# A change to a kernel

A Trainium2 kernel in raw Bass. Each change is traced through the code before it is run; then its result is given, and at the end why.

## The inputs

From the reference program:

~~~python
kernel_name = 'mk_gps_d2_gnn_r8_1495c2'
~~~

The reference program's inputs, by name, type and shape:

~~~text
x: float32 [6250, 256]
src: int32 [200000]
dst: int32 [200000]
edge_type_8: int32 [200000]
node_type_4: int32 [6250]
L0_gnn_k_linears: float32 [4, 256, 256]
L0_gnn_q_linears: float32 [4, 256, 256]
L0_gnn_v_linears: float32 [4, 256, 256]
L0_gnn_a_linears: float32 [4, 256, 256]
L0_gnn_relation_att: float32 [8, 4, 64, 64]
L0_gnn_relation_msg: float32 [8, 4, 64, 64]
L0_gnn_relation_pri: float32 [8, 4]
L0_gnn_skip: float32 [4]
L0_mix_Wqkv: float32 [1536, 256]
L0_mix_Wout: float32 [256, 512]
L0_mix_bout: float32 [256]
L0_ffn_attention_mask: float32 [8, 1, 1, 512]
L0_ffn_wr: float32 [256, 1]
L0_ffn_br: float32 [1]
L0_ffn_w1: float32 [256, 1024]
L0_ffn_b1: float32 [1024]
L0_ffn_w2: float32 [1024, 256]
L0_ffn_b2: float32 [256]
L1_gnn_W1: float32 [256, 64]
L1_gnn_b1: float32 [64]
L1_gnn_g1: float32 [64]
L1_gnn_be1: float32 [64]
L1_gnn_W2: float32 [64, 2]
L1_gnn_b2: float32 [2]
L1_gnn_g2: float32 [2]
L1_gnn_be2: float32 [2]
L1_gnn_Wd: float32 [2, 256]
L1_gnn_bd: float32 [256]
L1_mix_w_norm1: float32 [256]
L1_mix_w_qkv: float32 [256, 768]
L1_mix_w_out: float32 [256, 256]
L1_mix_b_out: float32 [256]
L1_mix_w_norm2: float32 [256]
L1_ffn_Wr: float32 [256, 8]
L1_ffn_br: float32 [8]
L1_ffn_W1: float32 [8, 256, 256]
L1_ffn_b1: float32 [8, 256]
L1_ffn_g1: float32 [8, 256]
L1_ffn_be1: float32 [8, 256]
L1_ffn_m1: float32 [8, 256]
L1_ffn_v1: float32 [8, 256]
L1_ffn_W2: float32 [8, 256, 256]
L1_ffn_b2: float32 [8, 256]
L1_ffn_g2: float32 [8, 256]
L1_ffn_be2: float32 [8, 256]
L1_ffn_m2: float32 [8, 256]
L1_ffn_v2: float32 [8, 256]
L1_ffn_Wo: float32 [8, 256, 256]
L1_ffn_bo: float32 [8, 256]
~~~

## The kernel

This version passes the check below. Parts that the changes do not touch are left out, as marked.

~~~python
from contextlib import ExitStack
import numpy as np
import concourse.bass as bass
from concourse import mybir
F32 = mybir.dt.float32
I32 = mybir.dt.int32
BF16 = mybir.dt.bfloat16
U32 = mybir.dt.uint32
ALU = mybir.AluOpType
ACT = mybir.ActivationFunctionType
AX = mybir.AxisListType
P = 128
# ... lines 13 to 15 left out
NT = 50
# ... lines 17 to 21 left out
G = 8
# ... lines 23 to 28 left out
CW = C_V + D
NS = 52
FAR = 1 << 20
HOTS = G * P + G * NT
# ... lines 33 to 40 left out
        self.eng, self.sem, self.n, self.base = eng, sem, 0, 0
# ... lines 42 to 63 left out
def wait_count(eng, sem, count):
    if not (isinstance(count, int) and count <= 0):
        eng.wait_ge(sem, count)
# ... lines 67 to 73 left out
def index_tables(nc, sem, bank, c, dram, src, dst, etype, ntype):
    with ExitStack() as ctx:
# ... lines 76 to 127 left out
        ready, gathered, turned, copied, stored = (sem(x) for x in (
# ... lines 129 to 133 left out
        def _(sp):
# ... lines 135 to 165 left out
            sp.wait_ge(copied, RB)
# ... lines 167 to 174 left out
        def _(v):
# ... lines 176 to 184 left out
            ch.done(v.tensor_scalar(node[:], c["iota"][:, 0:NT], fifty[:], None, ALU.add))
# ... lines 186 to 199 left out
            ch.done(v.tensor_scalar(kind_f[:], c["iota"][0:1, 0:NS], first_tile[0:1, 1:2], None, ALU.is_ge))
            ch.link(v.scalar_tensor_tensor(base[:], first_tile[:], float(P), bank[4][:, 0:4], ALU.mult, ALU.add))
            ch.done(v.scalar_tensor_tensor(kind_f[:], c["iota"][0:1, 0:NS], first_tile[0:1, 2:3], kind_f[:], ALU.is_ge, ALU.add))
            ch.link(v.tensor_tensor(rank[:], rank[:], base[:].unsqueeze(2).broadcast_to([P, 4, NT]), ALU.add))
            ch.done(v.scalar_tensor_tensor(kind_f[:], c["iota"][0:1, 0:NS], first_tile[0:1, 3:4], kind_f[:], ALU.is_ge, ALU.add))
# ... lines 205 to 212 left out
            ch.done(v.tensor_tensor(tile_hot, c["iota"][:, 0:NS].unsqueeze(1).broadcast_to([P, NT, NS]),
                                    at_of[:, 1, :].unsqueeze(2).broadcast_to([P, NT, NS]), ALU.is_equal))
            ch.done(v.tensor_tensor(place_hot, c["iota"][:].unsqueeze(1).broadcast_to([P, NT, P]),
# ... lines 216 to 230 left out
            ch.done(v.tensor_scalar(edge_of[:], c["iota"][:, 0:NB - 1].unsqueeze(1).broadcast_to([P, RB, NB - 1]),
# ... lines 232 to 300 left out
            for b in range(RB):
# ... lines 302 to 310 left out
                v.tensor_copy(tile_f[:, 0:1], slot[:]).then_inc(copied, 1)
# ... lines 312 to 328 left out
        def _(t):
# ... lines 330 to 342 left out
            for b in range(RB):
                if b >= 2:
                    t.wait_ge(copied, b - 1)
# ... lines 346 to 348 left out
def constants(nc, sb, sem):
    ident = sb("ident", [P, P])
    iota_i = sb("iota_i", [P, P], I32)
    iota = sb("iota", [P, P])
# ... lines 353 to 359 left out
    with nc.Block() as block:
        @block.gpsimd
        def _(g):
            g.memset(ident[:], 0.0).then_inc(made, 1)
            g.iota(iota_i[:], pattern=[[1, P]], base=0, channel_multiplier=0).then_inc(made, 1)
            g.iota(pcol_i[:], pattern=[[0, 1]], base=0, channel_multiplier=1).then_inc(made, 1)
            g.iota(tile_no_i[:], pattern=[[P, RB]], base=0, channel_multiplier=1).then_inc(made, 1)
# ... lines 367 to 370 left out
        def _(v):
            v.wait_ge(made, 4)
            v.tensor_copy(iota[:], iota_i[:]).then_inc(ready, 1)
# ... lines 374 to 377 left out
    return dict(ident=ident, iota=iota, pcol=pcol, tile_no=tile_no, ones=ones, zero=zero, ready=ready, n=6)
# ... lines 379 to 381 left out
def node_tables(nc, sem, psum, bank, c, dram, x_in, w, wqkv, wout, wmix):
    INNER = MH * DK
    with ExitStack() as ctx:
# ... lines 385 to 612 left out
        def _(a):
# ... lines 614 to 617 left out
            def weights_of(j):
                t_ = a.value_load(kinds[0:1, j:j + 1], min_val=0, max_val=3)
                wait_count(a, kv_made, j - 1)
                a.activation(wsl[:, j % 2], wkv[:, :, bass.ds(t_, 1), :].rearrange("p k t d -> p k (t d)"), ACT.Copy
                             ).then_inc(picked, 1)
            def take_half(j, half):
# ... lines 624 to 629 left out
                a.activation((km, vm)[half][:, j % 2], y, ACT.Copy).then_inc(halves_taken, 1)
# ... lines 631 to 634 left out
            def take_q(j):
# ... lines 636 to 638 left out
                a.activation(q[:, j % 2, :], bank[0][:, D:2 * D], ACT.Copy).then_inc(q_taken, 1)
            def high(j, n):
# ... lines 641 to 644 left out
                a.activation(tab[:, j % 2, :, kind * D + cc * P + DK:kind * D + cc * P + P],
                             bank[3 + n % 2 * 2].rearrange("p (r n) -> p r n", r=R), ACT.Copy).then_inc(high_taken, 1)
# ... lines 647 to 742 left out
PACK = G // 2
BITS = 6
def blocks_of(eng, packed, k):
    word = eng.value_load(packed[0:1, bass.ds(k, 1)], min_val=0, max_val=2 ** (PACK * BITS) - 1)
    return [((word >> (n * BITS)) & (2 ** BITS - 1)).with_bounds(min_val=0, max_val=NB - 1) for n in range(PACK)]
def pack_blocks(v, ch, blocks, packed_f, packed):
    four = blocks[:].rearrange("p (m n) -> p m n", n=PACK)
    ch.link(v.tensor_copy(packed_f[:], four[:, :, PACK - 1]))
    for n in range(PACK - 2, -1, -1):
        ch.link(v.scalar_tensor_tensor(packed_f[:], packed_f[:], float(2 ** BITS), four[:, :, n], ALU.mult, ALU.add))
    ch.link(v.tensor_copy(packed[:], packed_f[:]))
def attention_edges(nc, sem, psum, bank, c, dram):
    CHUNK = 16
    with ExitStack() as ctx:
# ... lines 757 to 773 left out
        step_sums = sbt("step_sums", [P, PACK, CW])
        blocks = step_sums[0:1].rearrange("p m n -> p (m n)")[:, 0:T // 2].bitcast(I32)
        packed_f = step_sums[0:1].rearrange("p m n -> p (m n)")[:, T // 2:T // 2 + T // G]
# ... lines 777 to 793 left out
        def _(sp):
# ... lines 795 to 824 left out
            sp.wait_ge(sum_added, GROUPS * PACK)
# ... lines 826 to 829 left out
        def _(g):
# ... lines 831 to 838 left out
            for i in range(1, ITER):
                for s in range(SLOTS):
                    g.wait_ge(index_ready, i * SLOTS + s + 1)
                    for n in range(G):
                        if n % 2 == 0:
                            g.wait_ge(sum_made, ((i - 1) * SLOTS + s) * PACK + n // 2 + 1)
# ... lines 845 to 847 left out
        def _(v):
            def turn(i, s, scores, rest, adds):
# ... lines 850 to 854 left out
                def add(n):
                    if not adds:
                        return
                    v.wait_ge(sum_copied, ka * PACK + n + 1)
                    if n or not isinstance(ka, int) or ka:
                        v.wait_ge(sum_added, ka * PACK + n)
                    o = acc[:, bass.ds(at[n], 1), :].rearrange("p b n -> p (b n)")
                    v.tensor_tensor(o, o, step_sums[:, n, :], ALU.add).then_inc(sum_added, 1)
# ... lines 863 to 919 left out
        def _(a):
            def copy(i, s):
                k = i * SLOTS + s
                if not isinstance(k, int) or k:
                    a.wait_ge(sum_added, k * PACK)
                    a.wait_ge(carry_stored, k * 16)
                for n in range(PACK):
                    a.wait_ge(sum_made, k * PACK + n + 1)
                    a.activation(step_sums[:, n, :], bank[4 + n % 2][:, 0:CW], ACT.Copy).then_inc(sum_copied, 1)
# ... lines 929 to 933 left out
            def store(i, s):
                k = i * SLOTS + s
                a.wait_ge(sum_copied, k * PACK + PACK)
                a.dma_start(dram["carry"][bass.ds(k * G, G)].rearrange("(m x) n -> x m n", x=2), step_sums[BW:P, :, :]
                            ).then_inc(carry_stored, 16)
            def mark(i, s):
                wait_after(a, scored, i, s)
                a.wait_ge(col_ready, i * SLOTS + s + 1)
                a.activation(kv[:, s, :, KC + C_LAST], col[:, s, 1, :], ACT.Copy).then_inc(marked[s], 1)
                a.activation(kv[:, s, :, KC + C_CNT], c["ones"][:, 0:G], ACT.Copy).then_inc(marked[s], 1)
            def places(i, s):
                k = i * SLOTS + s
                a.wait_ge(col_ready, k + 1)
                wait_count(a, sum_made, k * PACK)
                for n in range(G):
                    a.activation(ohs[:, n, :], c["iota"][:], ACT.Square, bias=col[:, s, 0, n:n + 1], scale=-1.0
# ... lines 950 to 955 left out
            def indices(i, s):
# ... lines 957 to 959 left out
                a.activation(index[:, s, :], in_chunk(k, slice(0, 1)).rearrange("p c g -> p (c g)").bitcast(I32), ACT.Copy
                             ).then_inc(index_ready, 1)
            def columns(i, s):
# ... lines 963 to 966 left out
                a.activation(col[:, s], in_chunk(k, slice(1, 3)), ACT.Copy).then_inc(col_ready, 1)
# ... lines 968 to 977 left out
        def _(t):
# ... lines 979 to 1000 left out
            def total(i, s):
# ... lines 1002 to 1006 left out
                for n in range(G):
                    m = n // 2
                    if n % 2 == 0 and (not isinstance(k, int) or k * PACK + m > 1):
                        t.wait_ge(sum_copied, k * PACK + m - 1)
# ... lines 1011 to 1019 left out
def merge_carried(nc, sem, psum, bank, c, dram):
    with ExitStack() as ctx:
# ... lines 1022 to 1032 left out
        final_p, before = sbt("final_p", [P, 1]), sbt("before", [P, RB])
# ... lines 1034 to 1079 left out
        def _(a):
# ... lines 1081 to 1084 left out
            for b in range(RB):
                a.wait_ge(added, b + 1)
                a.activation(tot[:, b, :], bank[5 + b % 2][:, 0:CW], ACT.Copy).then_inc(kept, 1)
# ... lines 1088 to 1172 left out
def after_attention(nc, sem, psum, bank, c, wmix, w, dram, x_out, dinv):
    with ExitStack() as ctx:
# ... lines 1175 to 1178 left out
        S = 8
# ... lines 1180 to 1238 left out
        def _(a):
            a.wait_ge(w_in, 64)
            a.activation(sg[:], skip[:], ACT.Sigmoid).then_inc(sg_ready, 1)
            for j in range(NS):
                a.wait_ge(turned, j + 1)
                wait_count(a, made, j - S + 1)
                a.activation(aggt[:, j % S].rearrange("p c n -> p (c n)"), bank[j % 4][:, 0:D], ACT.Copy).then_inc(aggt_ready, 1)
# ... lines 1246 to 1315 left out
def layernorm_scores(nc, sem, c, x_dram, base_out, w, score, rs, shift):
    S = 3
    with ExitStack() as ctx:
# ... lines 1319 to 1330 left out
        w_in, eps_ready, iota_made, dve = (sem(f"ls_{n}") for n in ("w_in", "eps", "iota", "dve"))
# ... lines 1332 to 1345 left out
        def _(g):
            g.iota(node_i[:], pattern=[[P, NT]], base=0, channel_multiplier=1).then_inc(iota_made, 1)
# ... lines 1348 to 1397 left out
def routed_ffn(nc, sem, psum, bank, c, w, score, rs, shift, x_in, x_out):
# ... lines 1399 to 1402 left out
    with ExitStack() as ctx:
# ... lines 1404 to 1415 left out
        before, tot, upto = sbt("before", [P, NT]), sbt("tot", [P, NT]), sbt("upto", [P, NT])
# ... lines 1417 to 1444 left out
        def _(g):
            g.affine_select(out=tri[:], in_=c["ones"][:], compare_op=ALU.is_gt, fill=0.0, base=0, pattern=[[1, P]],
                            channel_multiplier=-1).then_inc(tri_made, 1)
            g.iota(node_i[:], pattern=[[P, NT]], base=1, channel_multiplier=1).then_inc(iota_made, 1)
# ... lines 1449 to 1517 left out
        def _(a):
            def take(i):
# ... lines 1520 to 1522 left out
                a.activation(xt[:, i % 2, :, 0:cols], bank[6].rearrange("p (c n) -> p c n", c=2)[:, :, 0:cols], ACT.Copy).then_inc(taken, 1)
# ... lines 1524 to 1538 left out
        def _(v):
# ... lines 1540 to 1555 left out
            def search(half):
                for r in range(ROUNDS):
                    q = float(4 ** (ROUNDS - 1 - r))
                    j = half * ROUNDS + r
                    ch.link(v.tensor_scalar(cand[:], c["iota"][:, 1:4], q, low[:], ALU.mult, ALU.add))
# ... lines 1561 to 1601 left out
            for k in range(NT // PIECE):
# ... lines 1603 to 1605 left out
                ch.done(v.tensor_tensor(tile_hot[:, a:b, :], c["iota"][:, 0:FT].unsqueeze(1).broadcast_to([P, PIECE, FT]),
                                        over(at[:, 1, :]), ALU.is_equal))
                ch.done(v.tensor_tensor(place_hot[:, a:b, :], c["iota"][:].unsqueeze(1).broadcast_to([P, PIECE, P]),
# ... lines 1609 to 1664 left out
def layernorm_first_product(nc, sem, bank, c, x_dram, xt, xn_dram, w1, y_dram, y3_dram, dinv, rs1):
    with ExitStack() as ctx:
# ... lines 1667 to 1736 left out
                wait_after(v, sd_ready, i, s)
                v.reciprocal(rs[:, s], sd[:, s]).then_inc(rs_ready[s], 1)
                wait_after(v, rs_ready, i, s)
                wait_after(v, turned, i, s, 2)
                wait_after(v, stored, i, s, 2, per=16)
                wait_after(v, squared, i, s, 2, per=LT)
                for n in range(LT):
                    v.tensor_scalar(xn[:, s, n, :], x[:, s, n, :], mv[:, s, n, 0:1], rs[:, s, n:n + 1],
                                    ALU.subtract, ALU.mult).then_inc(xn_ready[s], 1)
            def take(i, s):
                wait_after(v, turned, i, s)
                first = (i * 2 + s) * LT * P
                for cc in range(2):
                    for n in range(3):
                        w = min(2, LT - 2 * n)
                        v.tensor_copy(xt[:, cc, first + 2 * n * P:first + (2 * n + w) * P].rearrange("p (t n) -> p t n", n=P),
                                      bank[3 * s + n][:, 0:w * D].rearrange("p (t c n) -> p t c n", c=2, n=P)[:, :, cc, :]
                                      ).then_inc(taken[s], 1)
            def take_y(i, s):
                k = i * 2 + s
                wait_after(v, y_made, i, s)
                wait_after(v, y_stored, i, s, 2, per=16)
                wait_after(v, part_less, i, s, 2, per=2)
                v.tensor_tensor(y[:, s], bank[6 + s][:, 0:LT * HID].rearrange("p (t n) -> p t n", n=HID),
                                dinv[:, k * LT:(k + 1) * LT].unsqueeze(2).broadcast_to([P, LT, HID]), ALU.mult
                                ).then_inc(y_ready[s], 1)
            v.memset(eps_rms[:], EPS_RMS).then_inc(eps_ready, 1)
            v.memset(eps[:], EPS_LN).then_inc(eps_ready, 1)
            spelled_out(groups, 2, ((0, normalise), (1, statistics), (-1, take), (-2, take_y)))
            v.wait_ge(rms_ready, 1)
            v.reciprocal(rs1[:], rs1[:]).then_inc(rms_done, 1)
            v.wait_ge(rms_done, 1)
        @block.scalar
        def _(a):
            a.wait_ge(eps_ready, 2)
            def root(i, s):
                wait_after(a, var_ready, i, s, per=LT)
                wait_after(a, rs_ready, i, s, 2)
                a.activation(sd[:, s, :], mv[:, s, :, 1], ACT.Sqrt, bias=eps[:]).then_inc(sd_ready[s], 1)
            def squares(i, s):
                k = i * 2 + s
                for n in range(LT):
                    wait_after(a, xn_ready, i, s, per=LT, less=LT - 1 - n)
                    if k or n >= 2:
                        m = k * LT + n - 2
                        wait_count(a, squared[m // LT % 2], m // LT // 2 * LT + m % LT + 1)
                    a.activation(junk[:, (k * LT + n) % 2, :], xn[:, s, n, :], ACT.Square,
                                 accum_out=ss[:, k * LT + n:k * LT + n + 1]).then_inc(squared[s], 1)
            def take_parts(i, s):
                wait_after(a, y_ready, i, s)
                wait_after(a, y3_stored, i, s, 2, per=16)
                a.activation(y3[:, s, :, 0, :], y[:, s], ACT.Copy).then_inc(part_taken[s], 1)
                for n in range(2):
                    wait_after(a, part_less, i, s, per=2, less=1 - n)
                    a.activation(y3[:, s, :, n + 1, :], less[:, s, n], ACT.Copy).then_inc(part_taken[s], 1)
            spelled_out(groups, 2, ((0, root), (-1, squares), (-3, take_parts)))
            for s in range(2):
                a.wait_ge(squared[s], groups // 2 * LT)
            a.activation(rs1[:], ss[:], ACT.Sqrt, bias=eps_rms[:], scale=1.0 / D).then_inc(rms_ready, 1)
        @block.tensor
        def _(t):
            t.wait_ge(w_in, 16)
            def turn(i, s):
                wait_after(t, taken, i, s, 2, per=6)
                for n in range(LT):
                    wait_after(t, xn_ready, i, s, per=LT, less=LT - 1 - n)
                    for cc in range(2):
                        ins = t.transpose(bank[3 * s + n // 2][:, (n % 2) * D + cc * P:(n % 2) * D + (cc + 1) * P],
                                          xn[:, s, n, cc * P:(cc + 1) * P], c["ident"][:])
                ins.then_inc(turned[s], 1)
            def first_product(i, s):
                wait_after(t, taken, i, s, per=6)
                wait_after(t, y_ready, i, s, 2)
                for n in range(LT):
                    k = (i * 2 + s) * LT + n
                    for cc in range(2):
                        ins = t.matmul(bank[6 + s][:, n * HID:(n + 1) * HID], xt[:, cc, k * P:(k + 1) * P], wf[:, cc, :],
                                       start=cc == 0, stop=cc == 1)
                ins.then_inc(y_made[s], 1)
            spelled_out(groups, 2, ((0, turn), (-1, first_product)))
# ... lines 1817 to 1823 stand in the diff
            return ctx.enter_context(nc.sbuf_tensor(f"g1_{nm}", shape, dt))
        def sems(*names):
            return (sem(f"g1_{n}") for n in names)
        def slots(nm):
            return [sem(f"g1_{nm}{s}") for s in range(S)]
        def pair(nm):
            return [sem(f"g1_{nm}{s}") for s in range(2)]
        acc = sbt("acc", [P, NB, W])
        row = sbt("row", [P, S, G, 3 * W], BF16)
        ends = sbt("ends", [P, GROUPS, 2, G])
        index = sbt("index", [P, S, G], I32)
        place = sbt("place", [P, S, G])
        keep = sbt("keep", [P, S, HOTS], BF16)
        tile_i, tile = sbt("tile_i", [P, S, G], I32), sbt("tile", [P, S, G])
        step_sums = sbt("step_sums", [P, S, PACK, W])
        blocks = sbt("blocks", [1, T // 2], I32)
        packed_f, packed = sbt("packed_f", [1, T // G]), sbt("packed", [1, T // G], I32)
        zrow = sbt("zrow", [NP - NB * BW, W])
        idle = sbt("idle", [P, 3, 640])
        wa = sbt("wa", [P, 2, QKV])
        wn = sbt("wn", [P, 2])
        wo = sbt("wo", [P, 2, D])
        vec = sbt("vec", [P, 2, D])
        b_out = sbt("b_out", [1, D])
        node, valid = sbt("node_i", [P, NT], I32), sbt("valid", [P, NT])
        xs = sbt("xs", [P, 2, 2, P])
        z, ez, pz = (sbt(n, [P, 2, 2 * D]) for n in ("z", "ez", "pz"))
        kk, vv = sbt("kk", [P, 2, D]), sbt("vv", [P, 2, D])
        kvd = sbt("kvd", [P, 2, P])
        ksum, kvm = sbt("ksum", [P, D]), sbt("kvm", [P, 2, D])
        x, xn, o = (sbt(n, [P, 4, D]) for n in ("x", "xn", "o"))
        qt = sbt("qt", [P, 2, D])
        t1, h, qz = z[:, :, 0:D], z[:, :, D:2 * D], ez[:, :, D:2 * D]
        junk = vv
        den, ss, sd, eps = sbt("den", [P, 2, MH]), sbt("ss", [P, 2]), sbt("sd", [P, 2]), sbt("eps", [P, 1])
        blocks_in, cleared, added, stored, gate = sems("blocks_in", "cleared", "added", "stored", "gate")
        pack_chain, w_in, chain, iota_made = sems("pack_chain", "w_in", "chain", "iota_made")
        first_ends_in, ends_in, index_ready, place_ready = sems("first_ends_in", "ends_in", "index_ready", "place_ready")
# ... lines 1862 to 1867 stand in the diff
        dens, q_ready, q_turned, qt_ready, mixed, h_ready, ss_ready, sd_ready, roots, biased, partial, scaled, o_ready = sems(
            "dens", "q_ready", "q_turned", "qt_ready", "mixed", "h_ready", "ss_ready", "sd_ready", "roots", "biased",
            "partial", "scaled", "o_ready")
        x_loaded, xn_loaded, o_stored = pair("x_loaded"), pair("xn_loaded"), pair("o_stored")
        block = ctx.enter_context(nc.Block())
        def groups_of(i, s):
            return [(i, 2 * s), (i, 2 * s + 1)]
        def of_tiles(part):
            def turn(i, s):
                if not isinstance(i, int) or i * 4 + s < NT:
                    part(i * 2 + s // 2, s % 2)
            return turn
        def of_pairs(part):
            def turn(i, s):
                if not isinstance(i, int) or i * 4 + s < NT:
                    part(i, s)
            return turn
        def two_tiles(a, i, s):
            return a[bass.ds((i * 4 + s) * P, 2 * P), :].rearrange("(t p) d -> p t d", p=P)
        def run(eng, edges, first, second, between=None, in_pairs=()):
            def placed(parts, first):
                return tuple((ahead, (lambda i, s, part=part: part(i + first, s)) if part in edges else
                              of_pairs(part) if part in in_pairs else of_tiles(part))
                             for ahead, part in parts)
            each_turn(PHASE, 4, placed(first, 0))
            if between is not None:
                between()
            each_turn(PHASE, 4, placed(second, PHASE // 4))
        @block.sync
        def _(sp):
            sp.dma_start(blocks[:], dram["blocks"].rearrange("(m x) -> m x", x=2)[:, 0:1].rearrange("m x -> x m"),
                         allow_slow_non_contiguous=True).then_inc(blocks_in, 16)
            for a, b, landed in ((0, S, first_ends_in), (S, GROUPS, ends_in)):
                sp.dma_start(ends[:, a:b].rearrange("p k c g -> p (k c g)"),
                             dram["ends"][:, a:b].rearrange("p k c g -> p (k c g)")).then_inc(landed, 16)
            sp.dma_start(wa[:], w["w_qkv"].rearrange("(c p) n -> p c n", p=P)).then_inc(w_in, 16)
            sp.dma_start(wn[:], w["w_norm1"].rearrange("(c p) -> p c", p=P), allow_slow_non_contiguous=True).then_inc(w_in, 16)
            sp.dma_start(wo[:], w["w_out"].rearrange("(c p) n -> p c n", p=P)).then_inc(w_in, 16)
            sp.dma_start(b_out[:], w["b_out"].unsqueeze(0)).then_inc(w_in, 16)
            for n, a in enumerate((w["w_norm2"], w["bd"])):
                sp.dma_start(vec[:, n, :], a.unsqueeze(0).broadcast_to([P, D])).then_inc(w_in, 16)
            for i in range(GROUPS // S):
                for m in range(S):
                    sp.wait_ge(hot_made[m], i + 1)
                    sp.wait_ge(tile_hot[m], i + 1)
                    sp.dma_start(dram["hots"][bass.ds(i * S + m, 1)].rearrange("k p n -> (k p) n"), keep[:, m, :]
                                 ).then_inc(hots_stored[m], 16)
            for m in range(S):
                sp.wait_ge(hots_stored[m], GROUPS // S * 16)
            sp.wait_ge(added, GROUPS * PACK)
            sp.wait_ge(cleared, 2)
            for a, b in ((0, 112), (112, BW)):
                sp.dma_start(out[0:NB * BW].rearrange("(b p) n -> p b n", p=BW)[a:b], acc[a:b]).then_inc(stored, 16)
            sp.dma_start(out[NB * BW:NP], zrow[:]).then_inc(stored, 16)
            sp.wait_ge(stored, 48)
        @block.gpsimd
        def _(g):
            def pause(j):
                wait_count(g, paused, j - 2)
                g.memset(idle[:, j % 3, :], 0.0).then_inc(paused, 1)
            def gather(i, m):
                g.wait_ge(index_ready, i * S + m + 1)
                wait_count(g, made[m], i)
                wait_alone(g, gate)
                for n in range(G):
                    g.indirect_dma_start(out=row[:, m, n, :], out_offset=None, in_=table,
                                         in_offset=bass.IndirectOffsetOnAxis(
                                             ap=index[:, m, n:n + 1].bitcast(U32), axis=0)).then_inc(gathered[m], 16)
                    if n % 4 == 3:
                        pause((i * S + m) * 2 + n // 4)
            g.iota(node[:], pattern=[[P, NT]], base=0, channel_multiplier=1).then_inc(iota_made, 1)
            for i in range(GROUPS // S):
                for m in range(S):
                    gather(i, m)
        @block.tensor
        def _(t):
            def sums(i, s):
# ... lines 1945 to 1957 stand in the diff
            def product(i, s):
                k = i * 2 + s
                wait_count(t, xs_ready, k + 1)
                wait_count(t, z_ready, k - 1)
                wait_count(t, v_ready, k)
                for cc in range(2):
                    t.matmul(bank[4 + 3 * s], xs[:, s, cc, :], wa[:, cc, 0:2 * D], start=cc == 0, stop=cc == 1)
                for cc in range(2):
                    ins = t.matmul(bank[5][:, 0:D], xs[:, s, cc, :], wa[:, cc, 2 * D:3 * D],
                                   start=cc == 0, stop=cc == 1)
                ins.then_inc(projected, 1)
            def add(i, s):
                k = i * 2 + s
                wait_count(t, k_ready, k + 1)
                wait_count(t, v_ready, k + 1)
                for cc in range(2):
                    t.matmul(bank[6][:, cc * P:(cc + 1) * P], vv[:, s, cc * P:(cc + 1) * P],
                             kk[:, s, cc * P:(cc + 1) * P], start=False, stop=False, skip_group_check=True)
                t.matmul(bank[6][:, D:2 * D], c["ones"][:], kk[:, s, :], start=False, stop=False,
                         skip_group_check=True).then_inc(summed, 1)
            def join():
                t.wait_ge(kvd_ready, 1)
                for cc in range(2):
                    ins = t.matmul(bank[5][:, cc * D:(cc + 1) * D], kvd[:, cc, :], wo[:, cc, :], start=True, stop=True)
                ins.then_inc(joined, 1)
                t.wait_ge(kvm_ready, 1)
            def turn(i, s):
                k = i * 2 + s
                wait_count(t, q_ready, k + 1)
                wait_count(t, h_ready, k - 1)
                t.transpose(bank[4 + 3 * s][:, 0:P], qz[:, s, 0:P], c["ident"][:])
                t.transpose(bank[4 + 3 * s][:, P:D], qz[:, s, P:D], c["ident"][:]).then_inc(q_turned, 1)
            def mix(i, s):
                k = i * 2 + s
                wait_count(t, qt_ready, k + 1)
                for cc in range(2):
                    t.matmul(bank[4 + 3 * s][:, D:2 * D], qt[:, s, cc * P:(cc + 1) * P], kvm[:, cc, :],
                             start=cc == 0, stop=False)
                t.matmul(bank[4 + 3 * s][:, D:2 * D], c["ones"][0:1, :], b_out[:], start=False, stop=True
                         ).then_inc(mixed, 1)
            t.wait_ge(w_ready, 3)
            t.matmul(bank[6], c["zero"][:, 0:P], c["zero"][:], start=True, stop=False, skip_group_check=True)
            run(t, (sums,), ((0, sums), (-2, add), (1, product)), ((0, sums), (0, mix), (1, turn)), join)
        @block.scalar
        def _(a):
            def columns_of(k, m):
                a.activation(index[:, m, :], ends[:, bass.ds(k, 1), 0, :].rearrange("p k g -> p (k g)").bitcast(I32), ACT.Copy
# ... lines 2005 to 2010 stand in the diff
            a.wait_ge(ends_in, 16)
            def copy(i, s):
                for ii, m in groups_of(i, s):
                    if not isinstance(ii, int) or ii + 1 < GROUPS // S:
                        a.wait_ge(gathered[m], ii * 16 * G + 16 * G)
                        a.wait_ge(hot_made[m], ii + 1)
# ... lines 2017 to 2023 stand in the diff
                wait_count(a, projected, k - 1)
                a.activation(xs[:, s], xt[:, :, bass.ds(k * P, P)], ACT.Copy).then_inc(xs_ready, 1)
            def exponential(i, s):
                k = i * 2 + s
                wait_count(a, z_ready, k + 1)
                wait_count(a, k_ready, k - 1)
                a.activation(ez[:, s], z[:, s], ACT.Exp).then_inc(exped, 1)
            def load_rows(i, s):
                if s % 2 == 0:
                    wait_count(a, h_ready, i * 4 + s - 2)
                    a.dma_start(xn[:, s:s + 2, :], two_tiles(xn_in, i, s)).then_inc(xn_loaded[s // 2], 16)
            def load_residual(i, s):
                if s % 2 == 0:
                    wait_count(a, o_ready, i * 4 + s - 2)
                    a.dma_start(x[:, s:s + 2, :], two_tiles(x_in, i, s)).then_inc(x_loaded[s // 2], 16)
            def store(i, s):
                if s % 2 == 1:
                    wait_count(a, o_ready, i * 4 + s + 1)
                    a.dma_start(two_tiles(r_out, i, s - 1), o[:, s - 1:s + 1, :]).then_inc(o_stored[s // 2], 16)
            def take(i, s):
                k = i * 2 + s
                wait_count(a, q_turned, k + 1)
                wait_count(a, mixed, k - 1)
                a.activation(qt[:, s], bank[4 + 3 * s][:, 0:D], ACT.Copy).then_inc(qt_ready, 1)
            def squares(i, s):
                k = i * 2 + s
                wait_count(a, h_ready, k + 1)
                wait_count(a, sd_ready, k)
                wait_count(a, o_ready, k - 1)
                a.activation(junk[:, s], h[:, s], ACT.Square, accum_out=ss[:, s:s + 1]).then_inc(ss_ready, 1)
                wait_count(a, ss_ready, k + 1)
                a.activation(sd[:, s:s + 1], ss[:, s:s + 1], ACT.Sqrt, bias=eps[:], scale=1.0 / D).then_inc(sd_ready, 1)
            run(a, (copy,), ((0, copy), (2, columns), (0, exponential)),
                ((-1, squares), (-2, store), (0, load_residual), (1, load_rows), (0, copy), (1, take)),
                in_pairs=(load_rows, load_residual, store))
            for s in range(2):
                a.wait_ge(o_stored[s], (NI + 1 - s) // 2 * 16)
        @block.vector
        def _(v):
            ch = Chain(v, chain)
            v.memset(acc[:], 0.0).then_inc(cleared, 1)
            v.memset(zrow[:], 0.0).then_inc(cleared, 1)
            v.wait_ge(blocks_in, 16)
            pack_blocks(v, Chain(v, pack_chain), blocks, packed_f, packed)
            ch.done(v.memset(eps[:], EPS_RMS))
            v.wait_ge(w_in, 16 * 6)
            for cc in range(2):
                v.tensor_scalar(wa[:, cc, :], wa[:, cc, :], wn[:, cc:cc + 1], None, ALU.mult).then_inc(w_ready, 1)
            v.wait_ge(iota_made, 1)
            ch.link(v.tensor_copy(valid[:], node[:]))
# ... lines 2074 to 2079 stand in the diff
                    v.wait_ge(index_ready, k + 1)
                    v.tensor_scalar(tile_i[:, m, :], index[:, m, :], 7, None, ALU.logical_shift_right).then_inc(tiled, 1)
                    v.wait_ge(place_ready, k + 1)
# ... lines 2083 to 2095 stand in the diff
                    k = ii * S + m
                    at = blocks_of(v, packed, k)
                    v.wait_ge(copied[m], ii + 1)
                    for n in range(PACK):
                        wait_count(v, added, k * PACK + n)
                        o_ = acc[:, bass.ds(at[n], 1), :].rearrange("p b n -> p (b n)")
                        v.tensor_tensor(o_, o_, step_sums[:, m, n, :], ALU.add).then_inc(added, 1)
            def scale(i, s):
                k = i * 2 + s
                wait_count(v, projected, k + 1)
                wait_count(v, both, 2 * k - 2)
                wait_count(v, summed, k - 1)
                r = rs1[:, bass.ds(k, 1)]
                v.tensor_scalar(z[:, s], bank[4 + 3 * s], r, None, ALU.mult).then_inc(z_ready, 1)
                v.tensor_scalar(vv[:, s], bank[5][:, 0:D], r, None, ALU.mult).then_inc(v_ready, 1)
            def keys(i, s):
                k = i * 2 + s
                v.tensor_scalar(pz[:, s], z[:, s], 0.0, None, ALU.max).then_inc(pos, 1)
                wait_count(v, pos, k + 1)
                wait_count(v, exped, k + 1)
                v.scalar_tensor_tensor(kk[:, s], ez[:, s, D:2 * D], 1.0, pz[:, s, D:2 * D], ALU.min, ALU.add
                                       ).then_inc(both, 1)
                v.scalar_tensor_tensor(xt[:, :, bass.ds(k * P, P)], ez[:, s, 0:D].rearrange("p (c n) -> p c n", c=2), 1.0,
                                       pz[:, s, 0:D].rearrange("p (c n) -> p c n", c=2), ALU.min, ALU.add).then_inc(both, 1)
                wait_count(v, both, 2 * k + 2)
                v.tensor_scalar(kk[:, s], kk[:, s], valid[:, bass.ds(k, 1)], None, ALU.mult).then_inc(k_ready, 1)
            def join():
                v.wait_ge(summed, NT)
                ch.done(v.tensor_copy(ksum[:], bank[6][:, D:2 * D]))
                ch.link(v.memset(kvd[:], 0.0))
                for b in range(4):
                    a_, b_ = b * HD1, (b + 1) * HD1
                    ch.done(v.tensor_copy(kvd[a_:b_, :, a_:b_],
                                          bank[6][:, 0:D].rearrange("p (c n) -> p c n", c=2)[a_:b_, :, a_:b_]))
                ch.settle()
                v.tensor_copy(junk[:, 1, 0:1], eps[:]).then_inc(kvd_ready, 1)
                v.wait_ge(joined, 1)
                v.tensor_copy(kvm[:].rearrange("p c n -> p (c n)"), bank[5]).then_inc(kvm_ready, 1)
            def denominators(i, s):
                k = i * 2 + s
                qk = xt[:, :, bass.ds(k * P, P)]
                v.tensor_tensor(t1[:, s].rearrange("p (c n) -> p c n", c=2), qk, ksum[:].rearrange("p (c n) -> p c n", c=2), ALU.mult
                                ).then_inc(dens, 1)
                wait_count(v, dens, k * 4 + 1)
                v.tensor_reduce(den[:, s, :], t1[:, s].rearrange("p (h d) -> p h d", h=MH), AX.X, ALU.add).then_inc(dens, 1)
                wait_count(v, dens, k * 4 + 2)
                v.tensor_scalar(den[:, s, :], den[:, s, :], EPS_RMS, None, ALU.add).then_inc(dens, 1)
                wait_count(v, dens, k * 4 + 3)
                v.reciprocal(den[:, s, :], den[:, s, :]).then_inc(dens, 1)
                wait_count(v, dens, k * 4 + 4)
                wait_count(v, q_turned, k - 1)
                v.tensor_tensor(qz[:, s].rearrange("p (c h d) -> p c h d", c=2, h=MH // 2), qk.rearrange("p c (h d) -> p c h d", h=MH // 2),
                                den[:, s, :].rearrange("p (c h) -> p c h", c=2).unsqueeze(3).broadcast_to([P, 2, MH // 2, HD1]), ALU.mult
                                ).then_inc(q_ready, 1)
            def residual(i, s):
                k, b = i * 4 + s, s % 2
                wait_count(v, mixed, k + 1)
                v.wait_ge(xn_loaded[s // 2], i * 16 + 16)
                v.tensor_tensor(h[:, b], xn[:, s], bank[4 + 3 * b][:, D:2 * D], ALU.add).then_inc(h_ready, 1)
            def finish(i, s):
                k, b = i * 4 + s, s % 2
                v.wait_ge(x_loaded[s // 2], i * 16 + 16)
                wait_count(v, o_stored[s // 2], i * 16)
                v.tensor_tensor(o[:, s], x[:, s], vec[:, 1, :], ALU.add).then_inc(scaled, 1)
                wait_count(v, sd_ready, k + 1)
                v.reciprocal(sd[:, b:b + 1], sd[:, b:b + 1]).then_inc(roots, 1)
                wait_count(v, scaled, 3 * k + 1)
                v.tensor_tensor(o[:, s], o[:, s], h[:, b], ALU.add).then_inc(scaled, 1)
                wait_count(v, roots, k + 1)
                v.scalar_tensor_tensor(pz[:, b, 0:D], h[:, b], sd[:, b:b + 1], vec[:, 0, :], ALU.mult, ALU.mult
                                       ).then_inc(scaled, 1)
                wait_count(v, scaled, 3 * k + 3)
                v.tensor_tensor(o[:, s], o[:, s], pz[:, b, 0:D], ALU.add).then_inc(o_ready, 1)
            run(v, (front, back), ((0, scale), (-1, keys), (1, front), (0, back)),
                ((2, denominators), (1, front), (-1, finish), (0, back), (0, residual)), join,
                in_pairs=(finish, residual))
def gcn_norm(nc, sem, psum, bank, c, name, W, sums_in, own, dinv, w, relu, w_next, out):
    with ExitStack() as ctx:
        def sbt(nm, shape, dt=F32):
            return ctx.enter_context(nc.sbuf_tensor(f"{name}_{nm}", shape, dt))
# ... lines 2176 to 2198 left out
        def _(g):
            g.iota(node[:], pattern=[[P, NT]], base=0, channel_multiplier=1).then_inc(iota_made, 1)
# ... lines 2201 to 2248 left out
def layernorm_with_graph(nc, sem, name, bank, c, r_dram, zn, w_graph, xt, x_out, w, ew):
    with ExitStack() as ctx:
# ... lines 2251 to 2357 left out
        def _(a):
# ... lines 2359 to 2370 left out
            def take(i, s):
                wait_after(a, turned, i, s)
                first = (i * 2 + s) * LT * P
                for cc in range(2):
                    for n in range(3):
                        w = min(2, LT - 2 * n)
                        a.activation(xt[:, cc, first + 2 * n * P:first + (2 * n + w) * P].rearrange("p (t n) -> p t n", n=P),
                                     bank[3 * s + n][:, 0:w * D].rearrange("p (t c n) -> p t c n", c=2, n=P)[:, :, cc, :],
                                     ACT.Copy).then_inc(taken[s], 1)
# ... lines 2380 to 2414 left out
def gcn_edges_narrow(nc, sem, psum, bank, c, dram, zt, sums):
    W = 2
    S = 4
# ... lines 2418 to 2424 left out
    with ExitStack() as ctx:
# ... lines 2426 to 2466 left out
        def _(sp):
# ... lines 2468 to 2475 left out
            def keep(m):
# ... lines 2477 to 2493 left out
            for k in range(GROUPS):
# ... lines 2495 to 2497 left out
                if k % PER == PER - 1 and k >= 2 * PER:
                    keep(k // PER - 2)
                if k % CHUNK == CHUNK - 1 and k >= 2 * CHUNK:
                    bring_back(k // CHUNK - 2)
            keep(EVICTIONS - 2)
            keep(EVICTIONS - 1)
# ... lines 2504 to 2513 left out
        def _(a):
            def evict(m):
# ... lines 2516 to 2518 left out
                a.activation(out[:, m % 2, :], bank[4 + m % 2], ACT.Copy).then_inc(evicted, 1)
# ... lines 2520 to 2549 left out
        def _(v):
# ... lines 2551 to 2583 left out
            for k in range(GROUPS):
# ... lines 2585 to 2588 left out
                if k == 8:
                    v.wait_ge(blocks_in, 16)
                    ch.link(v.tensor_copy(blk[:], blk_i[:]))
                    ch.link(v.tensor_tensor(block_hot[:], c["iota"][:, 0:NB].unsqueeze(1).broadcast_to([P, RB, NB]),
# ... lines 2593 to 2773 left out
    def sem(name):
        taken.append(nc.alloc_semaphore(name=name))
        return taken[-1]
# ... lines 2777 to 2804 left out
        psum = ctx.enter_context(nc.psum_tensor("psum", [P, 8, 512], F32))
        bank = [psum[:, b, :] for b in range(8)]
# ... lines 2807 to 2831 left out
        ew.update(bo=sb("experts_bo", [P, NE, D]), affine=sb("experts_affine", [P, 2, 2, 2 * NE]), br=sb("experts_br", [P, NE]))
# ... lines 2833 to 2849 left out
~~~

## The check

Each version is built for the chip and then run in the instruction-level simulator with its race detector on. The run must end, and the outputs must be finite and agree with the reference within bounds. A version can fail by a data race, a semaphore race, a deadlock, NaN or inf, wrong values, a read of memory that it has not written, or a refusal by the build. The simulator fills memory that was never written with NaN and refuses most reads of bytes that still belong to an earlier tile.

## Change 1, to the kernel above

~~~diff
--- before.py
+++ after.py
@@ -1817,7 +1817,7 @@
 def gcn_edges_and_mix1(nc, sem, psum, bank, c, dram, table, out, xt, w, xn_in, x_in, r_out, rs1):
     W = HID
     S = 8
-    SUMS = 4
+    SUMS = 3
     PHASE = GROUPS // 4
     with ExitStack() as ctx:
         def sbt(nm, shape, dt=F32):
@@ -1862,6 +1862,8 @@
         gathered, hot_made, made, copied = (slots(n) for n in ("gathered", "hot_made", "made", "copied"))
         tile_hot, hots_stored = (slots(n) for n in ("tile_hot", "hots_stored"))
         tiled, paused = sem("g1_tiled"), sem("g1_paused")
+        numbers_ready = sem("g1_numbers_ready")
+        numbers = bank[SUMS][:, 0:P]
         w_ready, xs_ready, projected, z_ready, v_ready, exped, pos, both, k_ready, summed = sems(
             "w_ready", "xs_ready", "projected", "z_ready", "v_ready", "exped", "pos", "both", "k_ready", "summed")
         kvd_ready, joined, kvm_ready = sems("kvd_ready", "joined", "kvm_ready")
@@ -1945,13 +1947,12 @@
                 for ii, m in groups_of(i, s):
                     t.wait_ge(hot_made[m], ii + 1)
                     t.wait_ge(gathered[m], ii * 16 * G + 16 * G)
-                    if m >= SUMS:
-                        t.wait_ge(copied[m - SUMS], ii + 1)
-                    else:
-                        wait_count(t, copied[m + SUMS], ii)
+                    k = ii * S + m
+                    if k >= SUMS:
+                        t.wait_ge(copied[(k - SUMS) % S], (k - SUMS) // S + 1)
                     for n in range(G):
                         for x in range(3):
-                            ins = t.matmul(bank[m % SUMS][:, n // 2 * W:(n // 2 + 1) * W], keep[:, m, n * P:(n + 1) * P],
+                            ins = t.matmul(bank[k % SUMS][:, n // 2 * W:(n // 2 + 1) * W], keep[:, m, n * P:(n + 1) * P],
                                            row[:, m, n, x * W:(x + 1) * W],
                                            start=n % 2 == 0 and x == 0, stop=n % 2 == 1 and x == 2)
                     ins.then_inc(made[m], 1)
@@ -2005,6 +2006,7 @@
                              ).then_inc(index_ready, 1)
                 a.activation(place[:, m, :], ends[:, bass.ds(k, 1), 1, :].rearrange("p k g -> p (k g)"), ACT.Copy
                              ).then_inc(place_ready, 1)
+            a.activation(numbers, c["iota"][:], ACT.Copy).then_inc(numbers_ready, 1)
             a.wait_ge(first_ends_in, 16)
             for m in range(S):
                 columns_of(m, m)
@@ -2017,7 +2019,7 @@
                         columns_of((ii + 1) * S + m, m)
                     a.wait_ge(made[m], ii + 1)
                     wait_count(a, added, ((ii - 1) * S + m + 1) * PACK)
-                    a.activation(step_sums[:, m].rearrange("p g n -> p (g n)"), bank[m % SUMS][:, 0:PACK * W], ACT.Copy
+                    a.activation(step_sums[:, m].rearrange("p g n -> p (g n)"), bank[(ii * S + m) % SUMS][:, 0:PACK * W], ACT.Copy
                                  ).then_inc(copied[m], 1)
             def columns(i, s):
                 k = i * 2 + s
@@ -2074,6 +2076,7 @@
             ch.link(v.tensor_scalar(valid[:], valid[:], float(N), None, ALU.is_lt))
             v.wait_ge(cleared, 2)
             v.tensor_copy(junk[:, 0, 0:1], eps[:]).then_inc(w_ready, 1)
+            v.wait_ge(numbers_ready, 1)
             def front(i, s):
                 for ii, m in groups_of(i, s):
                     k = ii * S + m
@@ -2083,13 +2086,13 @@
                     wait_count(v, made[m], ii)
                     wait_count(v, hots_stored[m], ii * 16)
                     v.tensor_tensor(keep[:, m, 0:G * P].rearrange("p (g n) -> p g n", n=P),
-                                    c["iota"][:].unsqueeze(1).broadcast_to([P, G, P]),
+                                    numbers.unsqueeze(1).broadcast_to([P, G, P]),
                                     place[:, m, :].unsqueeze(2).broadcast_to([P, G, P]), ALU.is_equal).then_inc(hot_made[m], 1)
                     v.wait_ge(tiled, 2 * k + 1)
                     v.tensor_copy(tile[:, m, :], tile_i[:, m, :]).then_inc(tiled, 1)
                     v.wait_ge(tiled, 2 * k + 2)
                     v.tensor_tensor(keep[:, m, G * P:HOTS].rearrange("p (g t) -> p g t", t=NT),
-                                    c["iota"][:, 0:NT].unsqueeze(1).broadcast_to([P, G, NT]),
+                                    numbers[:, 0:NT].unsqueeze(1).broadcast_to([P, G, NT]),
                                     tile[:, m, :].unsqueeze(2).broadcast_to([P, G, NT]), ALU.is_equal).then_inc(tile_hot[m], 1)
             def back(i, s):
                 for ii, m in groups_of(i, s):
~~~

### Trace

1. The hunks in order.
- `SUMS` goes from 4 to 3.
- New semaphore `numbers_ready`; new view `numbers = bank[3][:, 0:P]`, 128 fp32 columns of PSUM.
- TensorE `sums`: the guard on `copied` is rewritten with `k = ii * S + m`; the output bank becomes `bank[k % 3]`.
- ScalarE: a new `a.activation(numbers, c["iota"][:], ACT.Copy)` with an increment.
- ScalarE `copy`: it reads `bank[(ii * S + m) % 3]`.
- VectorE: new `v.wait_ge(numbers_ready, 1)` before `front`.
- VectorE `front`: both `is_equal` instructions read `numbers` instead of `c["iota"]`.

2. Which banks does this function touch? Sums now use 0, 1, 2. `product` writes `bank[4 + 3 * s]` (4 and 7) and `bank[5]`. `add` and the clearing matmul use `bank[6]`; `join` uses 5 and 6; `turn` and `mix` use 4 and 7. Bank 3 belongs to `numbers` alone. A `start` in another bank does not reach it, since the zero region is one bank, and `start` clears bits rather than data anyway.

3. Could the previous function still be using bank 3? `layernorm_first_product` transposes into `bank[3 * s + n // 2]`, which includes 3. VectorE's `take` reads those banks, `first_product` waits for `taken`, and `take_y` follows. The old function's own `nc.Block()` ends before the new function opens its own, the boundary that already separates the old use of banks 4 and 5 from the new one. The block helper's inside is not printed. An added local chain also closes the case: the VectorE reads must finish before `first_product`, but ScalarE in the new block has no explicit wait on them, so the order rests on the block boundary.

4. Is the iota source written? `constants` writes `iota` on VectorE in its own block, and other ScalarE code, such as `places`, has read it since. Columns 0..127 are all present.

5. Are the operands legal? The ScalarE write into PSUM is fp32, a 4-byte dtype, at the start of a bank. The VectorE instructions have one tensor input in PSUM (`numbers`) and one in SBUF (`place` or `tile`). The Trainium skill's PSUM page warns that two PSUM inputs make the second read as zeros; only one is present. The bf16 output `keep` lies in SBUF, so the narrow-write warning does not apply. `numbers.unsqueeze(1).broadcast_to([P, G, P])` has the same shape as before; `numbers[:, 0:NT]` takes 50 of 128 columns. Copy keeps the integers 0..127 exact.

6. Is the write ordered before the reads? The activation increments on completion, VectorE waits for 1, and `front` is only run later. Nobody rewrites bank 3, so one wait suffices. The activation has no preceding wait in its place, so VectorE cannot hang on it. After it, ScalarE does not touch bank 3; only VectorE reads, so no two engines meet there.

7. The ring of three, by hand. For k=0,1,2 there is no wait and the banks are 0,1,2. k=3 goes to bank 0 and waits for `copied[0] >= 1`. k=7 goes to bank 1 and waits for `copied[4] >= 1`, the copy of group 4, which was in bank 1. k=8 (ii=1, m=0) goes to bank 2 and waits for `copied[5] >= 1`; group 5 was in bank 2. k=10 goes to bank 1 and waits for `copied[7] >= 1`. k=11 goes to bank 2 and waits for `copied[0] >= 2`, group 8. k=100 (ii=12, m=4) goes to bank 1 and waits for `copied[1] >= 13`; group 97 has ii=12, m=1 and bank 1. The copy side uses the same `(ii * S + m) % SUMS`, after `made[m] >= ii + 1`. The last groups follow the same formula.

8. Does the tighter ring close a cycle? Let turn τ hold groups 2τ and 2τ+1. The second group now needs the copy of 2τ−2, in ScalarE turn τ−1, where the old ring needed 2τ−3. That copy needs `made` of 2τ−2, which TensorE issued in turn τ−1, and `added` eight groups back. Before it, ScalarE ran turn τ−2: `columns(τ)` needs `projected >= τ−1`, from TensorE turn τ−3; `exponential(τ−2)` needs `scale(τ−2)`, whose product was in turn τ−3. VectorE turn τ−1 supplies `front(τ)`, behind `keys(τ−2)`, which needs the exponential of ScalarE turn τ−2. TensorE's `product(τ)` in turn τ−1 needs `columns(τ)` and `scale(τ−1)`, the latter fed by product τ−1 of turn τ−2. Everything points backwards.

9. The second phase. In ScalarE turn τ−1, ahead of `copy`, stand `squares(τ−2)`, `store(τ−3)`, `load_residual(τ−1)` and `load_rows(τ)`. `squares(τ−2)` needs `residual(τ−2)`, which needs `mix(τ−2)` in TensorE turn τ−2, already behind. `store(τ−3)` needs `finish(τ−3)`, in VectorE turn τ−2, fed by the squares of ScalarE turn τ−2. `load_residual(τ−1)` needs `o_ready` τ−3 and `load_rows(τ)` needs `h_ready` τ−2. `denominators(τ+1)`, before `front(τ)` in VectorE turn τ−1, needs turns through τ−1, which TensorE makes in turn τ−2. No cycle.

10. The seam between phases. `placed(second, PHASE // 4)` shifts i, so k runs on and the bank ring is continuous. TensorE's `join` waits for `kvd_ready`; VectorE needs the first-phase copies, which ScalarE makes without any join of its own. That closes.

11. Is k a Python integer? `bank[k % SUMS]` indexes a list and `k >= SUMS` is a Python test, so a loop register would not do. The body of `each_turn` is left out. The `isinstance(ii, int)` tests allow either form. The printed GpSimd and SyncE loops over the same groups are Python `range` loops, and SyncE's still carries `bass.ds(i * S + m, 1)`, so `bass.ds` alone shows no register. This stays a residual risk.

12. Do removed waits leave something uncovered? The old `copied[m - SUMS]` and `copied[m + SUMS]` waits guarded only bank reuse. `keep` and `row` reuse is guarded by `made[m]` in `front` and `gather`, untouched. `step_sums` keeps its `added` wait.

13. Weighing. No fault is established. The riskiest new access is VectorE's repeated read of bank 3 written by ScalarE, closed by `v.wait_ge(numbers_ready, 1)` and by bank 3 having left the sums ring. Second is the bank reuse, closed by `t.wait_ge(copied[(k - SUMS) % S], (k - SUMS) // S + 1)`. The unseen form of `each_turn` is the main doubt. The forecast is a pass.

Verdict before the run: it passes the check (chance of passing: 80 in 100).

### Result

The version passed the check. It also gave the right result on a Trainium2 chip.

## Why change 1 passed

A near version failed with a data race:

~~~text
PsumBankConflict: PSUM bank conflict (core 0): PE WRITE(psum) and the earlier DVE READ(psum) both use PSUM bank 3, partitions 0-31, and nothing orders them: the earlier instruction is DVE instruction #4386 and engine PE is only synchronized with DVE instructions through #4362.
Prior Instruction I-83320 : DVE TensorTensor wait:S[g1_tiled]>=12 out=[dt.bfloat16@g1_keep_set+8144:[[11392, 128], [1, 400]]] in=[dt.float32@psum_set+1792:[[4096, 128], [0, 8], [1, 50]], dt.float32@g1_tile_set+40:[[64, 128], [1, 8], [0, 50]]] op=AluOpType.is_equal  update:S[g1_tile_hot5]++1
[cut]
~~~

From that version to this one:

~~~diff
--- before.py
+++ after.py
@@ -1818,5 +1818,5 @@
     W = HID
     S = 8
-    SUMS = 4
+    SUMS = 3
     PHASE = GROUPS // 4
     with ExitStack() as ctx:
@@ -1864,5 +1864,5 @@
         tiled, paused = sem("g1_tiled"), sem("g1_paused")
         numbers_ready = sem("g1_numbers_ready")
-        numbers = bank[SUMS - 1][:, PACK * W:PACK * W + P]
+        numbers = bank[SUMS][:, 0:P]
         w_ready, xs_ready, projected, z_ready, v_ready, exped, pos, both, k_ready, summed = sems(
             "w_ready", "xs_ready", "projected", "z_ready", "v_ready", "exped", "pos", "both", "k_ready", "summed")
@@ -1948,11 +1948,10 @@
                     t.wait_ge(hot_made[m], ii + 1)
                     t.wait_ge(gathered[m], ii * 16 * G + 16 * G)
-                    if m >= SUMS:
-                        t.wait_ge(copied[m - SUMS], ii + 1)
-                    else:
-                        wait_count(t, copied[m + SUMS], ii)
+                    k = ii * S + m
+                    if k >= SUMS:
+                        t.wait_ge(copied[(k - SUMS) % S], (k - SUMS) // S + 1)
                     for n in range(G):
                         for x in range(3):
-                            ins = t.matmul(bank[m % SUMS][:, n // 2 * W:(n // 2 + 1) * W], keep[:, m, n * P:(n + 1) * P],
+                            ins = t.matmul(bank[k % SUMS][:, n // 2 * W:(n // 2 + 1) * W], keep[:, m, n * P:(n + 1) * P],
                                            row[:, m, n, x * W:(x + 1) * W],
                                            start=n % 2 == 0 and x == 0, stop=n % 2 == 1 and x == 2)
@@ -2021,5 +2020,5 @@
                     a.wait_ge(made[m], ii + 1)
                     wait_count(a, added, ((ii - 1) * S + m + 1) * PACK)
-                    a.activation(step_sums[:, m].rearrange("p g n -> p (g n)"), bank[m % SUMS][:, 0:PACK * W], ACT.Copy
+                    a.activation(step_sums[:, m].rearrange("p g n -> p (g n)"), bank[(ii * S + m) % SUMS][:, 0:PACK * W], ACT.Copy
                                  ).then_inc(copied[m], 1)
             def columns(i, s):
~~~

The easiest place to break was VectorE's repeated read of `numbers` in PSUM while TensorE writes group sums. Nothing makes TensorE wait for every such read: `sums` waits for `hot_made[m]` of its own group, while `front` for later groups is already running.

`numbers = bank[SUMS][:, 0:P]` with `SUMS = 3` puts the table in bank 3, and `bank[k % SUMS]` confines the sums to banks 0 to 2. The other matmuls and transposes here use 4 to 7. The single `v.wait_ge(numbers_ready, 1)` then suffices.

The near version kept four sum banks and put the table in unused columns of the last. The message's read at `psum_set+1792` is 3 × 512 + 256, bank 3 beyond the sums. Its wait on `g1_tiled` for 12 equals 2k + 2, so k = 5. The PE write is in the same bank and nothing orders the pair; it is likely group 3, since `m % SUMS` is 3 only for m = 3 and 7, and a wait for `hot_made[7]` would cover group 5's read.

The deciding rule is in the message and in the Trainium skill's PSUM page: engines must be kept apart by bank and quadrant, and disjoint columns do not help. The near version on a chip: not run.

The smaller ring holds because each group waits for the copy of group k − 3, which used the same bank.

The trace in hindsight. The forecast was right. Steps 2 and 6 decided it: bank 3 has one write, then only VectorE reads. Step 7 recounts correctly, k = 100 included (bank 1, `copied[1]` at 13).

Step 3 is false in "so the order rests on the block boundary". ScalarE's own `take_parts` runs `wait_after(a, y_ready, i, s)`. `y_ready` follows `y_made`, and `first_product` waits for `taken`, so VectorE's bank 3 reads are done before ScalarE leaves that block. `wait_after` itself is not printed, and that this function comes just before is likely from the arguments only.

Step 11 rested on the left-out body of `each_turn`. The successful build settles that k can index the list, and the finished run settles the cycle question of steps 8 and 9.

To carry over. When a constant table moves into PSUM and is read throughout a loop, check that no other engine reads or writes anywhere in its bank without being ordered against those reads; free columns in that bank are not enough. If a bank ring shrinks to make room, recount that each group waits for the previous user of its bank.
